# Matmul issue order in the two accumulation chains of the exact steps (`pair_chain` and `sum_chain`)

A Trainium2 kernel in raw Bass, reviewed for correctness before it was run.

## The reference

~~~python
import numpy as np
import jax
import jax.numpy as jnp
def _softmax(x, axis=-1):
    return jax.nn.softmax(x, axis=axis)
def _gelu(x):
    return jax.nn.gelu(x, approximate=True)
def _silu(x):
    return jax.nn.silu(x)
def _sigmoid(x):
    return jax.nn.sigmoid(x)
def _layernorm(x, axis=-1, eps=1e-05):
    m = jnp.mean(x, axis=axis, keepdims=True)
    v = jnp.var(x, axis=axis, keepdims=True)
    return (x - m) / jnp.sqrt(v + eps)
def _scatter_add(tgt, idx, src, axis=0):
    return tgt.at[idx].add(src)
def _segment_sum(src, seg, n):
    return jax.ops.segment_sum(src, seg, n)
kernel_name = 'mk_adaln_ffn_d1_seqx_r4_020e3a'
def setup_inputs(seed: int=0):
    np.random.seed(seed)
    _w = jnp.asarray
    def _rec_inputs():
        import jax
        import jax.numpy as jnp
        _rk = jax.random.key(seed)
        x = -1.394e-06 + 0.9999 * jax.random.normal(jax.random.fold_in(_rk, 1), (64, 64, 512), jnp.float32)
        _lenS = 64 - jax.random.randint(jax.random.fold_in(_rk, 7), (64,), 0, max(1, 64 // 4) + 1, jnp.int32)
        _lenS2 = 64 - jax.random.randint(jax.random.fold_in(_rk, 8), (64,), 0, max(1, 64 // 4) + 1, jnp.int32)
        cond_2048 = -0.00499425 + 1.0058 * jax.random.normal(jax.random.fold_in(_rk, 11), (64, 512), jnp.float32)
        return (x, cond_2048)
    x, cond_2048 = _rec_inputs()
    def _L0_cond_setup():
        import jax, jax.numpy as jnp
        import numpy as np
        B, T, D = (16, 128, 512)
        key = jax.random.key(seed)
        k0, k1, k2, k3 = jax.random.split(key, 4)
        scale = 1.0 / np.sqrt(D)
        return {'initial_state': jax.random.normal(k0, (B, D), jnp.float32), 'inputs': jax.random.normal(k1, (B, T, D), jnp.float32), 'W_ih': jax.random.normal(k2, (D, 3 * D), jnp.float32) * scale, 'W_hh': jax.random.normal(k3, (D, 3 * D), jnp.float32) * scale, 'b_ih': jnp.zeros((3 * D,), jnp.float32), 'b_hh': jnp.zeros((3 * D,), jnp.float32)}
    _L0_cond_all = _L0_cond_setup()
    _L0_cond_in = {k: v for k, v in _L0_cond_all.items() if k in ('W_ih', 'W_hh', 'b_ih', 'b_hh')}
    del _L0_cond_all
    def _L0_ffn_setup():
        import jax, jax.numpy as jnp
        import numpy as np
        FP8_MAX = 448.0
        GLOBAL_DIV = 448.0 * 6.0
        def _fp8(x):
            return x.astype(jnp.float8_e4m3fn).astype(jnp.float32)
        def _reorder_quantize_x(x, idx):
            scale = jnp.max(jnp.abs(x)) / GLOBAL_DIV
            xr = (x / scale)[:, idx]
            scale_x = jnp.max(jnp.abs(xr), axis=1, keepdims=True) / FP8_MAX
            qx = _fp8(xr / scale_x)
            return (qx, scale_x, scale)
        def _qlinear(qx, scale_x, scale, W, idx, out_idx=None):
            Wr = W[:, idx]
            w_scale = jnp.max(jnp.abs(Wr), axis=1, keepdims=True) / FP8_MAX
            qw = _fp8(Wr / w_scale)
            y = qx * scale_x @ (qw * w_scale).T * scale
            if out_idx is not None:
                y = y[:, out_idx]
            return y
        key = jax.random.key(seed)
        ks = jax.random.split(key, 6)
        B, S, H, I = (2, 256, 512, 1408)
        return {'x': jax.random.normal(ks[0], (B, S, H), jnp.float32), 'w_gate': jax.random.normal(ks[1], (I, H), jnp.float32) * 0.02, 'w_up': jax.random.normal(ks[2], (I, H), jnp.float32) * 0.02, 'w_down': jax.random.normal(ks[3], (H, I), jnp.float32) * 0.02, 'up_reorder_index': jax.random.permutation(ks[4], jnp.arange(H, dtype=jnp.int64)), 'down_reorder_index': jax.random.permutation(ks[5], jnp.arange(I, dtype=jnp.int64))}
    _L0_ffn_all = _L0_ffn_setup()
    _L0_ffn_in = {k: v for k, v in _L0_ffn_all.items() if k in ('w_gate', 'w_up', 'w_down', 'up_reorder_index', 'down_reorder_index')}
    del _L0_ffn_all
    return {'x': x, 'cond_2048': cond_2048, 'L0_cond_W_ih': _L0_cond_in['W_ih'], 'L0_cond_W_hh': _L0_cond_in['W_hh'], 'L0_cond_b_ih': _L0_cond_in['b_ih'], 'L0_cond_b_hh': _L0_cond_in['b_hh'], 'L0_ffn_w_gate': _L0_ffn_in['w_gate'], 'L0_ffn_w_up': _L0_ffn_in['w_up'], 'L0_ffn_w_down': _L0_ffn_in['w_down'], 'L0_ffn_up_reorder_index': _L0_ffn_in['up_reorder_index'], 'L0_ffn_down_reorder_index': _L0_ffn_in['down_reorder_index']}
def reference(x, cond_2048, L0_cond_W_ih, L0_cond_W_hh, L0_cond_b_ih, L0_cond_b_hh, L0_ffn_w_gate, L0_ffn_w_up, L0_ffn_w_down, L0_ffn_up_reorder_index, L0_ffn_down_reorder_index):
    import jax
    import jax.numpy as jnp
    def _L0_cond_ref(initial_state, inputs, W_ih, W_hh, b_ih, b_hh):
        import jax, jax.numpy as jnp
        import numpy as np
        B, T, D = (16, 128, 512)
        def cell(h, x):
            gi = x @ W_ih + b_ih
            gh = h @ W_hh + b_hh
            i_r, i_z, i_n = jnp.split(gi, 3, axis=-1)
            h_r, h_z, h_n = jnp.split(gh, 3, axis=-1)
            r = jax.nn.sigmoid(i_r + h_r)
            z = jax.nn.sigmoid(i_z + h_z)
            n = jnp.tanh(i_n + r * h_n)
            h_new = (1.0 - z) * n + z * h
            return (h_new, h_new)
        xs = jnp.swapaxes(inputs, 0, 1)
        _, hs = jax.lax.scan(cell, initial_state, xs)
        return jnp.swapaxes(hs, 0, 1)
    def _L0_ffn_ref(x, w_gate, w_up, w_down, up_reorder_index, down_reorder_index):
        import jax, jax.numpy as jnp
        import numpy as np
        FP8_MAX = 448.0
        GLOBAL_DIV = 448.0 * 6.0
        def _fp8(x):
            return x.astype(jnp.float8_e4m3fn).astype(jnp.float32)
        def _reorder_quantize_x(x, idx):
            scale = jnp.max(jnp.abs(x)) / GLOBAL_DIV
            xr = (x / scale)[:, idx]
            scale_x = jnp.max(jnp.abs(xr), axis=1, keepdims=True) / FP8_MAX
            qx = _fp8(xr / scale_x)
            return (qx, scale_x, scale)
        def _qlinear(qx, scale_x, scale, W, idx, out_idx=None):
            Wr = W[:, idx]
            w_scale = jnp.max(jnp.abs(Wr), axis=1, keepdims=True) / FP8_MAX
            qw = _fp8(Wr / w_scale)
            y = qx * scale_x @ (qw * w_scale).T * scale
            if out_idx is not None:
                y = y[:, out_idx]
            return y
        B, S, H = x.shape
        xf = x.reshape(B * S, H)
        qx, sx, sc = _reorder_quantize_x(xf, up_reorder_index)
        g = _qlinear(qx, sx, sc, w_gate, up_reorder_index, out_idx=down_reorder_index)
        u = _qlinear(qx, sx, sc, w_up, up_reorder_index, out_idx=down_reorder_index)
        t = jax.nn.silu(g) * u
        qt, st, sct = _reorder_quantize_x(t, down_reorder_index)
        y = _qlinear(qt, st, sct, w_down, down_reorder_index)
        return y.reshape(B, S, H)
    x = x + _L0_ffn_ref(_L0_cond_ref(cond_2048, x, L0_cond_W_ih, L0_cond_W_hh, L0_cond_b_ih, L0_cond_b_hh), L0_ffn_w_gate, L0_ffn_w_up, L0_ffn_w_down, L0_ffn_up_reorder_index, L0_ffn_down_reorder_index)
    return x
_drawn_inputs = setup_inputs
def setup_inputs(seed=0):
    import zlib
    import numpy as np
    out = dict(_drawn_inputs(seed))
    spreads = {'L0_cond_b_ih': (0.0, 0.8), 'L0_cond_b_hh': (0.0, 0.8)}
    factors = {'cond_2048': 8.0,
     'L0_cond_W_ih': 3.775,
     'L0_cond_W_hh': 7.742,
     'L0_ffn_w_gate': 3.531,
     'L0_ffn_w_up': 3.677,
     'L0_ffn_w_down': 3.524}
    for name, (base, spread) in spreads.items():
        noise = np.random.default_rng([zlib.crc32(name.encode()), seed]).standard_normal(out[name].shape)
        drawn = base * np.exp(spread * noise) if base else spread * noise
        out[name] = jnp.asarray(drawn.astype(out[name].dtype))
    for name, factor in factors.items():
        out[name] = (out[name] * factor).astype(out[name].dtype)
    return out
~~~

## The kernel before

This version passed the check below.

Parts that the change does not touch are left out, as marked.

~~~python
import struct
from contextlib import ExitStack
import concourse.bass as bass
from concourse import mybir
ALU = mybir.AluOpType
ACT = mybir.ActivationFunctionType
AX = mybir.AxisListType.X
F32 = mybir.dt.float32
BF16 = mybir.dt.bfloat16
F16 = mybir.dt.float16
I16 = mybir.dt.int16
I32 = mybir.dt.int32
P = 128
FP8_MAX = 448.0
FP8_MIN_NORMAL_EXP = -6
GRID_SHIFT = 20
GRID = float(2 ** GRID_SHIFT)
GRID_FLOOR = 1.5 * 2.0 ** (FP8_MIN_NORMAL_EXP + GRID_SHIFT)
EXP_MASK = 0x7F80
HALF_BIT = 0x0040
COUNT_SCALE = 1.0 / 16
EXACT = 6
FINE = 2
X_SUMS = 4
STAGES = (((0, 0), (0, 1)), ((2, 0),), ((1, 0), (1, 1)), ((3, 0),), ((2, 1),), ((3, 1),), ((4, 1),), ((5, 1),))
X_ORDER = (0, 2, 1, 3)
PIECE_TOP = 2.0 ** 10
PEAK_MIN = 2.0 ** -60
ROUND = 1.5 * 2.0 ** 23
COARSE = 2.0 ** 5
GRID_UP = ROUND * COARSE
GRID_ONE = ROUND
GRID_DOWN = ROUND / COARSE
EXP32_MASK = 0x7F800000
HIGH12_MASK = -4096
BK = 16
BUFS = 4
PAIR = 2
SK = 8
W3, WX, W1, W2, W0, W00 = range(6)
W_KINDS = 6
A0, A1, A2, A1H, A3, A2H = range(6)
A_KINDS = 6
LOW_ROWS = (A0, A1, A0, A0, A2, A2, A1H, A3)
LOW_LOADS = ((0, W3, 5), (5, W1, 3))
WHOLE_ROWS = (A0, A1)
WHOLE_LOAD = (W0, 2)
SUM_ROWS = (A1H, A2H, A0, A0, A1H, A0, A1H, A0)
SUM_LOADS = ((0, W2, 2), (2, W3, 6))
HIGH_ONE = 2.0 ** 15
EXP_LO, EXP_HI = -87.80000305175781, 88.72
LOG2E, LN2_HI, LN2_LO = 1.4426950216293335, 0.693359375, -0.00021219444170128554
EXP_POLY = (0.00019875691214110702, 0.001398199936375022, 0.008333452045917511, 0.04166579619050026, 0.1666666567325592, 0.5)
TANH_MAX = 7.998811721801758
TANH_NUM = (-2.7607683663038313e-16, 2.0001879384549948e-13, -8.604671836165423e-11, 5.122297253024044e-08, 1.4857223504805006e-05, 0.0006372619536705315, 0.004893524572253227)
TANH_DEN = (1.1982583600911312e-06, 0.00011853470641653985, 0.0022684347350150347, 0.0048935250379145145)
TANH_SMALL = 0.0003999999607913196
EL_OPS = 204
TEMPS = 24
# ... lines 60 to 64 left out
FIRST_PARTS = {first: halves(first) for first in (TANH_NUM[0], TANH_DEN[0])}
# ... lines 66 to 68 left out
def build(nc, x, cond, w_ih, w_hh, b_ih, b_hh, w_gate, w_up, w_down, up_idx, dn_idx, out):
    B, T, D = x.shape
    I = w_gate.shape[0]
    G3 = 3 * D
    KD = D // P
    KI = I // P
    HALF = D // 2
    NT = T * B // P
    NPAIR = T // 2
    BODY = 4
    CH = [(o, min(512, I - o)) for o in range(0, I, 512)]
    assert B == 64 and D == 512 and I % P == 0 and T % BODY == 0 and len(CH) == 3
    WS = COUNT_SCALE ** -1 / FP8_MAX ** 2
    ctx = ExitStack()
    with ctx:
        def sb(name, shape, dt=F32):
            return ctx.enter_context(nc.sbuf_tensor(name, shape, dt))
        def sem(name):
            return ctx.enter_context(nc.semaphore(name))
        psum = ctx.enter_context(nc.psum_tensor("psum", [P, 8, 512], F32))
        all_states = nc.dram_tensor("all_states", [T, B, D], F32, kind="Internal").ap()
        NCOL = 2 * KI + KD
        row_scratch = nc.dram_tensor("row_scratch", [KD + KI + NCOL, P], F32, kind="Internal").ap()
# ... lines 92 to 100 left out
        x_gates = nc.dram_tensor("x_gates", [T - EXACT, P, 3 * HALF], F32, kind="Internal").ap()
# ... lines 102 to 105 left out
        NBK = D // BK
        SUBS = BK // SK
        UC = G3 // 2 // 2
        OPERANDS = 4
        PB = P // BK
        Q = 32
        WHOLE_KINDS = len(WHOLE_ROWS)
        LOW_SEL = B - SK
        WHOLE_SEL = (WHOLE_KINDS - 1) * SK
        with ExitStack() as ex:
            def esb(name, shape, dt=F32):
                return ex.enter_context(nc.sbuf_tensor(name, shape, dt))
            ex_ident = esb("ex_ident", [P, P])
            w_rows = nc.dram_tensor("w_rows", [2 * NBK, SUBS * W_KINDS * SK, G3], F16, kind="Internal").ap()
# ... lines 120 to 130 left out
            PLAIN = EXACT - X_SUMS
            gates_plain = esb("gates_plain", [P, PLAIN, 2 * UC])
            X_PAIRS = (T - EXACT) // 2
            WINDOWS = EXACT - FINE
# ... lines 135 to 140 left out
            pieces = nc.dram_tensor("pieces", [X_SUMS + 1, A_KINDS, D, B], F16, kind="Internal").ap()
            low_a = esb("low_a", [P, 3, NBK, SUBS, B], F16)
            whole_a = esb("whole_a", [P, 2, NBK, B], F16)
            LOW_ROWS_IN = 16 * 2 * len(LOW_ROWS)
            FINE_ROWS_IN = LOW_ROWS_IN + 16 * 2 * SUBS * WHOLE_KINDS
            def esem(name):
                return ex.enter_context(nc.semaphore(name))
# ... lines 148 to 172 left out
            CUTS = 11
# ... lines 174 to 182 left out
            def load_whole(eng, operand, m, slot):
                for u in range(2):
                    for sub in range(SUBS):
                        for j, kind in enumerate(WHOLE_ROWS):
                            at = u * B + Q + (sub * WHOLE_KINDS + j) * SK
                            eng.dma_start(whole_a[at:at + SK, m],
                                          pieces[operand, kind].rearrange("(c s k) b -> s k c b", s=SUBS, k=SK)[sub]).then_inc(rows_of_in[slot], 16)
            def x_banks(rows, *gates):
                return psum[:, rows, :], [(psum[:, rz, 0:2 * HALF], psum[:, new, 0:HALF]) for rz, new in gates]
            WINDOW_BANKS = x_banks(6, (0, 1), (4, 5))
# ... lines 193 to 242 left out
            with ExitStack() as sx:
                def ssb(name, shape, dt=F32):
                    return sx.enter_context(nc.sbuf_tensor(name, shape, dt))
                def ssem(name):
                    return sx.enter_context(nc.semaphore(name))
                CHUNKS = 2 * KD
# ... lines 249 to 294 left out
                SCALE_LINKS = 7
                SPLIT_LINKS = 7
                with nc.Block() as block:
                    def write_kind(eng, n, kind, done):
                        rows = w_rows[n * PB:(n + 1) * PB].rearrange("q (s j k) n -> j (q s) k n", s=SUBS, j=W_KINDS)
                        eng.dma_start(rows[kind], split[:, n % 2, kind, :]).then_inc(done[n % 2], 16)
                    def cut_done(n, link):
                        return SPLIT_LINKS * n + SCALE_LINKS + 1 + link
# ... lines 303 to 364 left out
                    def _(v):
# ... lines 366 to 409 left out
                        for c in range(CHUNKS):
                            v.wait_ge(raw_in[c], 16)
                            nc.vector.tensor_reduce(mxs[:, c:c + 1], raw[:, c, :], AX, ALU.max, apply_absolute_value=True).then_inc(max_done, 1)
                        nc.vector.memset(peaks[:], 0.0).then_inc(pks, 1)
                        v.wait_ge(pks, 1)
                        v.wait_ge(x_max_in, 32)
                        nc.vector.tensor_reduce(peaks[0:B, 2:3], x_flat[0:B, 0:EXACT * D], AX, ALU.max, apply_absolute_value=True).then_inc(pks, 1)
                        nc.vector.tensor_reduce(peaks[B:2 * B, 3:4], x_flat[B:2 * B, 0:D], AX, ALU.max, apply_absolute_value=True).then_inc(pks, 1)
                        v.wait_ge(max_done, CHUNKS)
                        for m in range(2):
                            nc.vector.tensor_reduce(peaks[:, m:m + 1], mxs[:, m * KD:(m + 1) * KD], AX, ALU.max).then_inc(pks, 1)
                        v.wait_ge(pks, 5)
                        nc.vector.tensor_scalar(peaks[:, 3:4], peaks[:, 3:4], 1.0, None, ALU.max).then_inc(pks, 1)
                        v.wait_ge(peak_turned, 1)
                        link(nc.vector.tensor_reduce(peak[:], ps_k[0:OPERANDS, 0:P], AX, ALU.max))
                        link(nc.vector.tensor_scalar(peak[:], peak[:], PEAK_MIN, None, ALU.max))
                        link(nc.vector.tensor_scalar(power[:].bitcast(I32), peak[:].bitcast(I32), EXP32_MASK, None, ALU.bitwise_and))
                        link(nc.vector.memset(ones4[:], 1.0))
                        nc.vector.tensor_scalar(spread[:], ex_ident[0:OPERANDS, 0:OPERANDS], power[:], None, ALU.mult).then_inc(spread_ok, 1)
                        v.wait_ge(spread_mm, 1)
                        link(nc.vector.tensor_copy(pow_all[:], ps_k[:, P:P + OPERANDS]))
# ... lines 431 to 469 left out
                    def _(pe):
# ... lines 471 to 473 left out
                        pe.wait_ge(spread_ok, 1)
                        nc.tensor.matmul(ps_k[:, P:P + OPERANDS], ones4[:], spread[:], start=True, stop=True).then_inc(spread_mm, 1)
                        pe.wait_ge(x_max_in, 32)
                        for t, dst in enumerate(turned_x):
# ... lines 478 to 502 left out
            with ExitStack() as sx:
                def ssb(name, shape, dt=F32):
                    return sx.enter_context(nc.sbuf_tensor(name, shape, dt))
                def ssem(name):
                    return sx.enter_context(nc.semaphore(name))
# ... lines 508 to 519 left out
                COUNT_AT = 2
# ... lines 521 to 524 left out
                LATER = (2, 1, 3)
                SPLIT = A_KINDS * KD * B // 2
# ... lines 527 to 556 left out
                SEL_BANKS = (4, 5, 6)
                TURN_BANK = 7
                SELS = len(SEL_BANKS)
                FIRST = P // BK
                ps_a = [psum[:, TURN_BANK, j * P:(j + 1) * P] for j in range(2)]
                ps_a_both = psum[:, TURN_BANK, 0:2 * P]
                AHEAD = (0, BUFS)
                LOADED = 16 * 4
                WHOLE_LOADED = 16 * 2 * SUBS * 2
# ... lines 566 to 603 left out
                with nc.Block() as block:
                    @block.sync
                    def _(sp):
# ... lines 607 to 618 left out
                        def load(t, m, c, buf):
                            n = stage_of(t, m)
                            fine = len(STAGES[n]) == 2
                            sp.wait_ge(run_ok[1], emptied(t, m, c))
                            src = w_rows[bass.ds(c + m * NBK, 1)].rearrange("a r n -> r (a n)")
                            for part in range(2):
                                own = src[:, part * 2 * UC:(part + 1) * 2 * UC].rearrange("(s r) n -> s r n", s=SUBS)
                                for row, kind, kinds in LOW_LOADS if fine else SUM_LOADS:
                                    to = low_w[part * B + row * SK:part * B + (row + kinds) * SK, buf, :]
                                    sp.dma_start(to.rearrange("p (s n) -> p s n", s=SUBS),
                                                 own[:, kind * SK:(kind + kinds) * SK].rearrange("s r n -> r s n")).then_inc(w_in[buf], 16)
                                if fine:
                                    for sub in range(SUBS):
                                        kind, kinds = WHOLE_LOAD
                                        at = part * B + Q + sub * kinds * SK
                                        for bq in range(2):
                                            sp.dma_start(whole_w[at:at + kinds * SK, buf, :, bq, :],
                                                         own[sub, kind * SK:(kind + kinds) * SK].rearrange("r (h c) -> r h c", h=2)
                                                         ).then_inc(whole_in[buf], 16)
# ... lines 638 to 691 left out
                    def _(pool):
                        nc.gpsimd.memset(low_hot[:, 0, 0, 0:1], 0.0).then_inc(hot_ok, 1)
                        nc.gpsimd.iota(colno_i[:], pattern=[[P, KI]], base=0, channel_multiplier=1).then_inc(colno_ok, 1)
                        def make(t, m, c, buf, slot):
                            fine = t < FINE
                            if m == 1 and t > 0:
                                pool.wait_ge(placed, placed_by(t) + placed_for(t, c))
                                pool.wait_ge(placed_second, placed_by(t) + placed_for(t, c))
                            pool.wait_ge(hot_ok, block_no(t, m, c) + 1)
                            pool.wait_ge(run_ok[1], emptied(t, m, c))
                            if fine:
                                nc.gpsimd.tensor_tensor(
                                    whole_hot[:, buf].rearrange("p s k c -> p (s k) c"),
                                    whole_a[:, m, bass.ds(c, 1), :].to_broadcast([P, 2 * BK, B]),
                                    whole_mask[:].rearrange("p s k -> p (s k)").unsqueeze(2).to_broadcast([P, 2 * BK, B]),
                                    ALU.mult).then_inc(whole_ok, 1)
                                pool.wait_ge(whole_ok, fine_no(t, m, c) + 1)
                            nc.gpsimd.tensor_tensor(
                                low_hot[:, buf].rearrange("p (s k) b -> p s k b", s=SUBS),
                                low_a[:, slot, bass.ds(c, 1), :, :].rearrange("p a s b -> p (a s) b").unsqueeze(2).to_broadcast([P, SUBS, SK, B]),
                                sum_mask[:].unsqueeze(1).unsqueeze(3).to_broadcast([P, SUBS, SK, B]),
# ... lines 713 to 726 left out
                        for t in range(FINE, EXACT):
                            sum_blocks(pool, lambda c, buf: make(t, 1, c, buf, ROWS_H), FIRST)
                    def picked(n, rows):
                        return psum[rows, SEL_BANKS[n % SELS], 0:KD * B].rearrange("p (g b) -> p g b", b=B)
                    def pick_of(t, n):
                        return (n // 2, n % 2) if t < FINE else (n, 0)
                    @block.scalar
                    def _(a):
# ... lines 735 to 743 left out
                        def x_window(t):
# ... lines 745 to 752 left out
                            for n in steps:
                                take_out(a, n, WINDOW_BANKS)
                                if n + 2 in steps:
                                    place_bias(n + 2, WINDOW_BANKS)
                                if n % 2 == 0 and n // 2 + 1 in pairs:
                                    copy_rows(a, n // 2 + 1, WINDOW_BANKS)
                        def place(t):
# ... lines 760 to 768 left out
                        def bases(t):
                            def base(c, m):
                                for u in range(2):
                                    a.wait_ge(run_ok[u], block_no(t, m, c) - 1 + AHEAD[u])
                                    for bq in range(2):
                                        last = nc.scalar.activation(whole_w[u * B:u * B + Q, m, 1, bq, :],
                                                                    run[m][u][(2 + bq) * Q:(3 + bq) * Q, :], ACT.Copy, scale=1.0 / HIGH_ONE)
                                    last.then_inc(base_a[u], 1)
                            for m in range(2):
                                a.wait_ge(run_ok[1], emptied(t, m, 0))
                                for u in range(2):
                                    own = slice(u * B, u * B + Q)
                                    for bq in range(2):
                                        last = nc.scalar.activation(whole_w[own, m, 1, bq, :], zero_row[own, :], ACT.Copy)
                                    last.then_inc(base_a[u], 1)
                            pair_blocks(a, base, 1)
                        def x_one_hots(t):
                            def make(c, buf):
                                a.wait_ge(hot_ok, block_no(t, 0, c) + 1)
                                a.wait_ge(run_ok[1], emptied(t, 0, c))
                                for k in range(SK):
                                    last = nc.scalar.activation(low_hot[:, buf, k::SK, :],
                                                                low_a[:, ROWS_X2, bass.ds(c, 1), :, :].rearrange("p a s b -> p (a s) b"),
                                                                ACT.Copy, scale=sum_scale[:, k:k + 1])
                                last.then_inc(hot_ok, 1)
                            a.wait_ge(rows_of_in[ROWS_X2], LOW_ROWS_IN * (t - FINE + 1))
                            sum_blocks(a, make)
                        bases(0)
                        x_one_hots(2)
                        place(1)
                        bases(1)
                        a.wait_ge(run_ok[1], block_no(3, 0, 0) + BUFS)
                        for k in range(KD):
                            a.dma_start(w_x[:, k, :], w_ih[k * P:(k + 1) * P, :]).then_inc(w_x_in, 16)
                        x_one_hots(3)
                        for t in range(FINE, EXACT):
                            place(t)
                            x_window(t)
                        for buf in range(2):
                            a.wait_ge(x_stored[buf], 16 * X_PAIRS)
                    @block.tensor
                    def _(pe):
                        nc.tensor.matmul(psum[:, 0, 0:UC], zeros[:], zero_row[:], start=True, stop=True).then_inc(run_ok[1], BUFS)
                        def clear(t, m):
                            for u in range(2):
                                nc.tensor.matmul(run[m][u], zeros[:], zero_row[:], start=True, stop=True, skip_group_check=True)
                        def pair_chain(t):
                            rows = [slice(u * B, (u + 1) * B) for u in range(2)]
                            def add_whole(m, u, sign, kk):
                                for j in range(4):
                                    last = nc.tensor.matmul(run[m][u][j * Q:(j + 1) * Q, :], whole_hot[rows[u], m, sign, kk, j % 2 * Q:(j % 2 + 1) * Q],
                                                            whole_w[rows[u], m, j // 2, j % 2, :],
                                                            start=False, stop=True, skip_group_check=True)
                                return last
                            def add_low(m, u, kk):
                                for j in range(4):
                                    at = (kk // SK * 2 + j // 2) * UC
                                    nc.tensor.matmul(run[m][u][j * Q:(j + 1) * Q, :], low_hot[rows[u], m, kk, j % 2 * Q:(j % 2 + 1) * Q],
                                                     low_w[rows[u], m, at:at + UC],
                                                     start=False, stop=True, skip_group_check=True)
                            def term(m, kk):
                                for u in range(2):
                                    add_whole(m, u, 1, kk)
                                for u in range(2):
                                    add_low(m, u, kk)
                                for u in range(2):
                                    last = add_whole(m, u, 0, kk)
                                    if kk == BK - 1:
                                        last.then_inc(run_ok[u], 1)
                            with pe.Fori(0, NBK) as c:
                                for m in range(2):
                                    based = c * 2 + (fine_no(t, m, 0) + 1)
                                    w_ready = c * LOADED + (loaded_before(stage_of(t, m), m) + LOADED)
                                    whole_ready = c * WHOLE_LOADED + (t * NBK + 1) * WHOLE_LOADED
                                    hot_ready = c * 2 + (block_no(t, m, 0) + 2)
                                    for value in (based, w_ready, whole_ready, hot_ready):
                                        pe.compute_val(value)
                                    for u in range(2):
                                        pe.wait_ge(base_v[u], fine_no(t, m, 0) + 1)
                                        pe.wait_ge(base_v[u], based)
                                        pe.wait_ge(base_a[u], based)
                                    pe.wait_ge(w_in[m], w_ready)
                                    pe.wait_ge(whole_in[m], whole_ready)
                                    pe.wait_ge(hot_ok, hot_ready)
                                    for kk in range(BK):
                                        term(m, kk)
                        def sum_chain(t, m):
                            with pe.Fori(0, NBK // BUFS) as n:
                                for j in range(BUFS):
                                    buf = sum_buf(j)
                                    w_ready = n * LOADED + (loaded_before(stage_of(t, m), buf) + LOADED)
                                    hot_ready = n * BUFS + (block_no(t, m, j) + 2)
                                    for value in (w_ready, hot_ready):
                                        pe.compute_val(value)
                                    pe.wait_ge(hot_ok, block_no(t, m, 0) + 2)
                                    pe.wait_ge(w_in[buf], w_ready)
                                    pe.wait_ge(hot_ok, hot_ready)
                                    for kk in range(BK):
                                        for u in range(2):
                                            for half in range(2):
                                                own = slice(u * B, (u + 1) * B)
                                                at = (kk // SK * 2 + half) * UC
                                                last = nc.tensor.matmul(run[m][u][half * B:(half + 1) * B, :], low_hot[own, buf, kk, :], low_w[own, buf, at:at + UC],
                                                                        start=False, stop=True, skip_group_check=True)
                                            if kk == BK - 1:
                                                last.then_inc(run_ok[u], 1)
                        def turn(t):
                            if t == 1:
                                pe.wait_ge(later_cut, CUTS * len(LATER))
                            pe.wait_ge(state_ok, t)
                            need(pe, cut_h, CUTS * (t - 1))
                            for j in range(2):
                                last = nc.tensor.transpose(ps_a[j], state[:, j * P:(j + 1) * P], ex_ident[:])
                            last.then_inc(turned, 1)
                        def pick(t):
                            pe.wait_ge(cut_h, CUTS * t)
                            for n in range(places(t)):
                                group, whole = pick_of(t, n)
                                if whole:
                                    shift, kinds, pick_rows = WHOLE_SEL, WHOLE_ROWS, whole_sel[:, group]
                                else:
                                    shift, kinds, pick_rows = LOW_SEL, LOW_ROWS if t < FINE else SUM_ROWS, low_sel[:, group]
                                if n >= SELS:
                                    pe.wait_ge(placed, placed_by(t) + n - SELS + 1)
                                    pe.wait_ge(placed_second, placed_by(t) + n - SELS + 1)
                                for row, kind in enumerate(kinds):
                                    last = nc.tensor.matmul(psum[:, SEL_BANKS[n % SELS], 0:KD * B], pick_rows[:, shift - row * SK:shift - row * SK + P],
                                                            a_split[:, kind].rearrange("p g b -> p (g b)"),
                                                            start=row == 0, stop=row == len(kinds) - 1)
                                last.then_inc(selected, 1)
                        def x_window(t):
                            pe.wait_ge(w_x_in, 16 * KD)
                            pe.wait_ge(gates_ok[0], 2 * X_SUMS)
                            x_pairs(pe, window_of(t), w_x, WINDOW_BANKS)
                        for t in range(FINE):
                            if t > 0:
                                turn(t)
                                pick(t)
                            for m in range(2):
                                need(pe, gates_ok[m], (X_ORDER.index(t) if m == 0 else t) * 2)
                                clear(t, m)
                            pair_chain(t)
                            pe.wait_ge(gates_ok[0], 2 * X_ORDER.index(t) + 2)
                            clear(t + FINE, 0)
                            sum_chain(t + FINE, 0)
                        for t in range(FINE, EXACT):
                            turn(t)
                            pe.wait_ge(gates_ok[1], t * 2)
                            clear(t, 1)
                            pick(t)
                            sum_chain(t, 1)
                            x_window(t)
                    @block.vector
                    def _(v):
                        def cut_later():
                            n = [0]
                            def link(ins):
                                n[0] += 1
                                ins.then_inc(later_cut, 1)
                                v.wait_ge(later_cut, n[0])
                            for at, t in enumerate(LATER):
                                for _ in cut(v, link, turned_x[t], scale[:, 2:3], later_rest[0], later_rest[1],
                                             [later_split[at][:, kind] for kind in range(A_KINDS)]):
                                    pass
                                assert n[0] == CUTS * (at + 1)
                        def cut_state(t):
                            n = [CUTS * (t - 1)]
# ... lines 936 to 956 left out
                        def first_bases(t):
                            for m in range(2):
                                v.wait_ge(run_ok[1], emptied(t, m, 0))
                                for u in range(2):
                                    nc.vector.memset(whole_w[u * B:u * B + Q, m, 0, :, :], 0.0).then_inc(base_v[u], 1)
                        def next_base(t, m, c, u):
                            v.wait_ge(run_ok[u], block_no(t, m, c) - 1 + AHEAD[u])
                            for bq in range(2):
                                last = nc.vector.tensor_scalar(whole_w[u * B:u * B + Q, m, 0, bq, :], run[m][u][bq * Q:(bq + 1) * Q, :],
                                                               1.0 / HIGH_ONE, None, ALU.mult)
                            last.then_inc(base_v[u], 1)
                        def finish(work):
                            for _ in work:
                                pass
                        def count_columns():
# ... lines 972 to 979 left out
                            for lo, width, first, chunks in ((0, D, 0, KD), (D, I, KD, KI)):
                                link(nc.vector.tensor_copy(idx_f[:, 0:width], idx_b[:, lo:lo + width]))
                                for k in range(chunks):
                                    link(nc.vector.tensor_scalar(equal[:, 0:width], idx_f[:, 0:width], colno[:, k:k + 1], None,
                                                                 ALU.is_equal, ALU.add,
                                                                 accum_out=cnt[:, first + k:first + k + 1]))
                            link(nc.vector.tensor_scalar(cnt_s[:], cnt[:], COUNT_SCALE, None, ALU.mult))
                            nc.vector.tensor_scalar(used[:], cnt[:], 1.0, None, ALU.min).then_inc(cnt_ok, 1)
                        def chain_bases(t):
                            for c in range(1, NBK):
# ... lines 990 to 994 left out
                        def gate_values(t, m):
                            dst = gates_h[:] if m else gates_x[:, x_slot(t), :]
                            for u in range(2):
                                v.wait_ge(run_ok[u], block_no(t, m, NBK - 1) + 1 + AHEAD[u])
                                nc.vector.scalar_tensor_tensor(by_half(dst)[:, u], run[m][u].rearrange("p (g c) -> p g c", g=3), unscale[:, m:m + 1],
                                                               by_half(bias[:, m, :])[:, u], ALU.mult, ALU.add).then_inc(gates_ok[m], 1)
                        def alternate(one, other):
# ... lines 1002 to 1008 left out
                        def elementwise(t):
                            n = [0]
                            made = {}
                            def put(ins, name=None):
                                n[0] += 1
                                ins.then_inc(el, 1)
# ... lines 1015 to 1023 left out
                            NS = slice(2 * HALF, 3 * HALF)
                            T_ = [tmp[:, j, :] for j in range(TEMPS)]
                            streams = T_[0:6], T_[6:12]
                            r_gate, z_gate, pre, cl, x2, num, den, bh, bl, one_z, zh, inv_den = T_[12:24]
                            def sigmoid(gate, at, temps, name):
                                xx, nn, rr, poly, r2, power = temps
                                cols = slice(at * HALF, (at + 1) * HALF)
                                k = put(stt(xx, gi[:, cols], -1.0, gh[:, cols], ALU.mult, ALU.subtract))
                                yield
# ... lines 1033 to 1070 left out
                                after(k)
                                k = put(ts(poly, poly, 1.0, None, ALU.add))
                                yield
                                after(k)
# ... lines 1075 to 1082 left out
                            def rounded_sum(s_, p_, u_, v_, c, p_n, w, w_n):
# ... lines 1084 to 1101 left out
                                after(k)
                            def fma(dst, a, a_n, b, bh, bl, c, temps, name, done=None):
                                ah, al, p_, s_, u_, v_ = temps
                                after(a_n)
# ... lines 1106 to 1281 left out
        with ExitStack() as sx:
            def ssb(name, shape, dt=F32):
                return sx.enter_context(nc.sbuf_tensor(name, shape, dt))
            def ssem(name):
                return sx.enter_context(nc.semaphore(name))
# ... lines 1287 to 1314 left out
            with nc.Block() as block:
# ... lines 1316 to 1343 left out
                def _(v):
# ... lines 1345 to 1347 left out
                    def quantise_head(raw, mask, cols, scale_col, m, done, before):
                        need(v, q_ok, before)
                        nc.vector.tensor_tensor(masked[:, cols], raw, mask, ALU.mult).then_inc(masked_ok, 1)
                        v.wait_ge(masked_ok, done + 1)
                        nc.vector.tensor_reduce(wmx[:, m:m + 1], masked[:, cols], AX, ALU.max, apply_absolute_value=True).then_inc(wmx_ok, 1)
                        v.wait_ge(wmx_ok, done + 1)
                        nc.vector.tensor_scalar(scale_col, wmx[:, m:m + 1], WS, None, ALU.mult).then_inc(wscale_ok, 1)
                        nc.vector.reciprocal(winv[:, m:m + 1], wmx[:, m:m + 1]).then_inc(winv_ok, 1)
                        v.wait_ge(winv_ok, done + 1)
                        nc.vector.tensor_scalar(wsc[:, m, 0:1], winv[:, m:m + 1], FP8_MAX, None, ALU.mult).then_inc(max_ok, 1)
                        nc.vector.tensor_scalar(wsc[:, m, 1:2], winv[:, m:m + 1], FP8_MAX * GRID, None, ALU.mult).then_inc(max_ok, 1)
                    def quantise_tail(cols, done):
                        v.wait_ge(val_ok, 2 * (done + 1))
# ... lines 1361 to 1437 left out
        with ExitStack() as sx:
            def ssb(name, shape, dt=F32):
                return sx.enter_context(nc.sbuf_tensor(name, shape, dt))
            def ssem(name):
                return sx.enter_context(nc.semaphore(name))
# ... lines 1443 to 1534 left out
            FIRST_TURN = 8
            STEPS = T - EXACT
            FULL = STEPS // BODY
            ALL_PAIRS = STEPS // 2
            PAIRS = BODY // 2
# ... lines 1540 to 1558 left out
            with nc.Block() as block:
# ... lines 1560 to 1835 left out
                def _(v):
                    def state_max(t):
                        v.wait_ge(hm_ok, t + 1)
                        need(v, keep_ok, t)
                        nc.vector.tensor_reduce(hmx[:], hm, AX, ALU.max, apply_absolute_value=True).then_inc(hmx_ok, 1)
                        v.wait_ge(hmx_ok, t + 1)
                        nc.vector.reciprocal(hinv[:], hmx[:]).then_inc(hinv_ok, 1)
                        v.wait_ge(hinv_ok, t + 1)
                        nc.vector.tensor_scalar(hsc[:], hinv[:], FP8_MAX, None, ALU.mult).then_inc(hsc_ok, 1)
                        nc.vector.tensor_scalar(hscg[:], hinv[:], FP8_MAX * GRID, None, ALU.mult).then_inc(hsc_ok, 1)
                    def state_round(t):
                        v.wait_ge(hval_ok, 2 * (t + 1))
# ... lines 1848 to 1886 left out
                    def t_max(t):
                        v.wait_ge(t_ok, 3 * (t + 1))
                        need(v, keep_t, t)
                        nc.vector.tensor_reduce(mx[:], t_t, AX, ALU.max, apply_absolute_value=True).then_inc(tmx_ok, 1)
                        v.wait_ge(tmx_ok, t + 1)
                        nc.vector.reciprocal(inv[:], mx[:]).then_inc(tinv_ok, 1)
                        v.wait_ge(tinv_ok, t + 1)
                        nc.vector.tensor_scalar(sc[:], inv[:], FP8_MAX, None, ALU.mult).then_inc(tsc_ok, 1)
                        nc.vector.tensor_scalar(scg[:], inv[:], FP8_MAX * GRID, None, ALU.mult).then_inc(tsc_ok, 1)
                    def tile_work(t):
                        if live(t):
# ... lines 1898 to 1949 left out
_INS = ['x', 'cond_2048', 'L0_cond_W_ih', 'L0_cond_W_hh', 'L0_cond_b_ih', 'L0_cond_b_hh', 'L0_ffn_w_gate', 'L0_ffn_w_up',
        'L0_ffn_w_down', 'L0_ffn_up_reorder_index', 'L0_ffn_down_reorder_index']
def kernel(**inputs):
# ... lines 1953 to 1958 left out
    for name in _INS:
        a = _np.ascontiguousarray(inputs[name])
        arrays[f"in_{name}"] = a
        args.append(nc.dram_tensor(f"in_{name}", a.shape, _mybir.dt.from_np(a.dtype), kind="ExternalInput").ap())
    out = nc.dram_tensor("out_y", inputs['x'].shape, F32, kind="ExternalOutput").ap()
# ... lines 1964 to 1966 left out
~~~

## The change

The two halves `u` of each chain use different row halves of the PE array (partitions 0–63 and 64–127) and accumulate into different PSUM banks. The change puts `u` in the innermost loop, so that consecutive matmuls alternate between row groups and the next weight load can overlap the matmul in flight. Within each half the additions keep their order, and each half still raises `run_ok[u]` once per block, on its own last matmul.

~~~diff
--- before.py
+++ after.py
@@ -813,29 +813,30 @@
                             for u in range(2):
                                 nc.tensor.matmul(run[m][u], zeros[:], zero_row[:], start=True, stop=True, skip_group_check=True)
                         def pair_chain(t):
                             rows = [slice(u * B, (u + 1) * B) for u in range(2)]
-                            def add_whole(m, u, sign, kk):
+                            def add_whole(m, sign, kk):
+                                last = [None, None]
                                 for j in range(4):
-                                    last = nc.tensor.matmul(run[m][u][j * Q:(j + 1) * Q, :], whole_hot[rows[u], m, sign, kk, j % 2 * Q:(j % 2 + 1) * Q],
-                                                            whole_w[rows[u], m, j // 2, j % 2, :],
-                                                            start=False, stop=True, skip_group_check=True)
+                                    for u in range(2):
+                                        last[u] = nc.tensor.matmul(run[m][u][j * Q:(j + 1) * Q, :], whole_hot[rows[u], m, sign, kk, j % 2 * Q:(j % 2 + 1) * Q],
+                                                                   whole_w[rows[u], m, j // 2, j % 2, :],
+                                                                   start=False, stop=True, skip_group_check=True)
                                 return last
-                            def add_low(m, u, kk):
+                            def add_low(m, kk):
                                 for j in range(4):
-                                    at = (kk // SK * 2 + j // 2) * UC
-                                    nc.tensor.matmul(run[m][u][j * Q:(j + 1) * Q, :], low_hot[rows[u], m, kk, j % 2 * Q:(j % 2 + 1) * Q],
-                                                     low_w[rows[u], m, at:at + UC],
-                                                     start=False, stop=True, skip_group_check=True)
+                                    for u in range(2):
+                                        at = (kk // SK * 2 + j // 2) * UC
+                                        nc.tensor.matmul(run[m][u][j * Q:(j + 1) * Q, :], low_hot[rows[u], m, kk, j % 2 * Q:(j % 2 + 1) * Q],
+                                                         low_w[rows[u], m, at:at + UC],
+                                                         start=False, stop=True, skip_group_check=True)
                             def term(m, kk):
-                                for u in range(2):
-                                    add_whole(m, u, 1, kk)
-                                for u in range(2):
-                                    add_low(m, u, kk)
-                                for u in range(2):
-                                    last = add_whole(m, u, 0, kk)
-                                    if kk == BK - 1:
-                                        last.then_inc(run_ok[u], 1)
+                                add_whole(m, 1, kk)
+                                add_low(m, kk)
+                                last = add_whole(m, 0, kk)
+                                if kk == BK - 1:
+                                    for u in range(2):
+                                        last[u].then_inc(run_ok[u], 1)
                             with pe.Fori(0, NBK) as c:
                                 for m in range(2):
                                     based = c * 2 + (fine_no(t, m, 0) + 1)
                                     w_ready = c * LOADED + (loaded_before(stage_of(t, m), m) + LOADED)
@@ -863,16 +864,16 @@
                                     pe.wait_ge(hot_ok, block_no(t, m, 0) + 2)
                                     pe.wait_ge(w_in[buf], w_ready)
                                     pe.wait_ge(hot_ok, hot_ready)
                                     for kk in range(BK):
-                                        for u in range(2):
-                                            for half in range(2):
+                                        for half in range(2):
+                                            for u in range(2):
                                                 own = slice(u * B, (u + 1) * B)
                                                 at = (kk // SK * 2 + half) * UC
                                                 last = nc.tensor.matmul(run[m][u][half * B:(half + 1) * B, :], low_hot[own, buf, kk, :], low_w[own, buf, at:at + UC],
                                                                         start=False, stop=True, skip_group_check=True)
-                                            if kk == BK - 1:
-                                                last.then_inc(run_ok[u], 1)
+                                                if kk == BK - 1 and half == 1:
+                                                    last.then_inc(run_ok[u], 1)
                         def turn(t):
                             if t == 1:
                                 pe.wait_ge(later_cut, CUTS * len(LATER))
                             pe.wait_ge(state_ok, t)
~~~

## The check

The check is the build for the chip, then a run in the instruction-level simulator with its race detector on. The run must end, and the outputs must be finite and agree with the reference within bounds. The ways it can end:

A. it passes
B. a data race: two accesses to the same memory (SBUF, PSUM or DRAM) that nothing orders, a PSUM bank conflict among them
C. a semaphore race: a wait that different increments can meet, or an increment or clear that is not ordered with a wait and can change what the wait sees
D. deadlock or hang: instructions wait on each other for ever, whether the build finds the cycle, the simulator stops, or the run times out
E. NaN or inf turns up in an output or on the way
F. wrong values: finite, but they differ from the reference by more than the check allows
G. a read of memory that was never written or still holds another tile's data, or an access out of bounds
H. the build refuses the kernel: no space, an operand or instruction that the hardware rules do not allow, or a check of the builder such as low-precision accumulation
I. the chip stops the program with an error

## The review, before the run

The change only permutes TensorE instructions and moves the points where `run_ok` is raised. The risks are accumulation order, PSUM banks, and what `run_ok[0]` and `run_ok[1]` promise to other engines.

**Accumulation order.** In `pair_chain` the target is `run[m][u][j * Q:(j + 1) * Q, :]`. For one (m, u, j) the old order per `kk` was whole sign 1, low, whole sign 0. The new `term` calls `add_whole(m, 1, kk)`, `add_low(m, kk)`, `add_whole(m, 0, kk)`, which is the same sequence for every address. The arguments match the new signatures. In `sum_chain` each (u, half) still gets one addition per `kk`, in rising `kk`. The sums should be bit-identical.

**PSUM banks.** UC = 1536 / 4 = 384 fp32 columns, or 1536 bytes, so two `run` slices cannot share a 2 KiB bank. `WINDOW_BANKS`, `SEL_BANKS` and `TURN_BANK` take 0, 1, 4, 5, 6 and 7 while `run[1]` is live, which leaves banks 2 and 3 for it. The Trainium skill's PSUM page says that matmuls from different row tiles into one bank and quadrant collide. Here row half `u` always writes the bank of `run[m][u]`, so alternating halves also alternates banks. `start=False` is kept, so no written-bits are cleared.

**`run_ok` counts.** In `pair_chain`, `last[u]` ends as the j = 3 matmul of half `u`, and both increments occur once, at `kk == BK - 1`. In `sum_chain`, `kk == BK - 1 and half == 1` is true once per `u`. Each block therefore adds 1 to each semaphore, as before. The initial `then_inc(run_ok[1], BUFS)` and `AHEAD = (0, BUFS)` still fit: after zero-based block b the values are b + 1 and b + 1 + 4.

**What `run_ok[1]` promises.** Loads and one-hot builders overwrite rows of both halves after `wait_ge(run_ok[1], emptied(...))`. That needs u = 1 to issue the final matmul of the block. With `u` innermost, the last instruction is j = 3, u = 1 (or half = 1, u = 1), so this holds. The Trainium skill's TensorE page states that matmuls start and finish in program order, so the u = 0 reads are covered too.

**What `run_ok[0]` promises.** Its readers are `next_base`, `base` and `gate_values`. Each touches only `run[m][u]`, and the base writers only `whole_w[u * B:u * B + Q, ...]`. The increment sits on the last u = 0 matmul of the block. The only matmul of that block still outstanding is j = 3, u = 1, which reads rows 64–127 and writes the other bank. DVE and ACT may therefore read bank u = 0 and overwrite rows 0–31 safely. The wait `block_no(t, m, c) - 1 + AHEAD[u]` asks for block (m, c − 1), and PE cannot start block (m, c) before `base_v[u]` and `base_a[u]` reach `based`.

**Waits and deadlock.** No PE wait moved. All of them precede the `kk` loop, and nothing inside a block waits for `run_ok[0]` of that same block. A later `run_ok[0]` only narrows the lead of half 0. The `Fori` trip counts and `compute_val` values are untouched.

**Shapes and indices.** The weight slice `j % 2 * Q`, the moving slices `j // 2, j % 2`, and `at` are unchanged in both chains. Every slice was already used in the old order, so there is no new operand form, unwritten byte or extra memory.

**Least trusted place.** `last[u].then_inc(run_ok[u], 1)` now attaches an increment to `last[0]` after `last[1]` has already been emitted, inside a `Fori` body. The visible old code always attached to the newest instruction. The call is made on the instruction's own handle, so it should land on that matmul. A builder that rejects a late update would break it.

Chances: A 0.94, B 0.015, C 0.01, D 0.01, E 0.002, F 0.01, G 0.003, H 0.008, I 0.002.

Forecast: A.

## The result

The version passed the check. It also gave the right result on a Trainium2 chip.

## Which parts matter

Each of these was run through the same check:

- the change without its part at lines 817 to 837 (from `def add_whole(m, u, sign, kk):`) of the kernel before: passed the check
- the change without its part at lines 867 to 868 (from `for u in range(2):`) of the kernel before: passed the check
- the change without its part at lines 873 to 874 (from `if kk == BK - 1:`) of the kernel before: failed with a data race ("RaceCondition: Single-core race (core 0) / WRITE(low_hot) without proper synchronization with prior op READ(low_hot) which is PE instruction #24708, but this WRITE is only synchronized with PE instructions through #24707. / Prior Instruction I-4419 :  PE Matmult out=[dt.float32@psum_set+262144:[[4096, 64], [1, 384]]] in=[dt.float16@low_w_set+4224:[[6144, 64], [1, 384]], dt.float16@low_hot_set+3008:[[4096, 64], [1, 64]]] start_tensor_calc=False stop_tensor_calc=True tile_size=(64, 64) tile_position=(0, 64) ")

## Why

The change keeps every sum, every bank and every semaphore count as it was. It lets the two halves `u` take turns, which also moves the `run_ok[0]` increment later in the block.

**The increment in `sum_chain`.** This is the sensitive spot. With `u` innermost, the new line `if kk == BK - 1 and half == 1:` is true once per `u`. Each `run_ok[u]` therefore rises by one per block, on the last matmul of that half. The last matmul of the block is half 1, u = 1, and it carries the `run_ok[1]` increment.

Two runs decide how much this guard matters. With the new guard and the old loop order (lines 867 to 868 put back), the check passed. The guard is right in either nesting.

With the new loop order and the old guard (lines 873 to 874 put back), the check failed with a data race. At its old depth the `if` stands inside `for half`, after the loop over `u` has ended. Python then still holds u = 1, so `last.then_inc(run_ok[u], 1)` runs twice per block on `run_ok[1]` and never on `run_ok[0]`. The first of the two comes after half 0, with two matmuls of the block still to issue.

The tool message fits this:

- In `low_hot_set+3008` the row is 4096 elements, so the operand starts on partition 0, which is u = 0.
- With 64 columns per `kk`, 3008 / 64 = 47 = 2 * 16 + 15, which is buffer 2, kk = 15.
- `psum_set+262144` with rows of 4096 is partition 64, so half 1.
- `low_w_set+4224` agrees: 2 * 1536 + 3 * 384, where `at` is (15 // 8 * 2 + 1) * 384.

The named read is thus the half 1, u = 0 matmul at kk = 15. In the new order it directly follows the half 0, u = 1 matmul that carries the early increment. The message says the write is synchronised only through #24707, one before #24708.

Waits such as `a.wait_ge(run_ok[1], emptied(t, 0, c))` in front of a `low_hot` write rely on that count. The message does not name the engine of the write.

**The release of shared buffers.** Loads and one-hot writers touch rows of both halves, but of the two `run_ok` semaphores the printed ones wait on `run_ok[1]` alone. That rests on u = 1 issuing last and on matmuls completing in program order. In `pair_chain` the last matmul is j = 3, u = 1, and `last[1]` carries the increment. Putting `u` in the order 1, 0 would leave a u = 0 read after that increment; that was not run.

**The late increment in `pair_chain`.** `last[u].then_inc(run_ok[u], 1)` attaches to `last[0]` after `last[1]` was emitted. The whole version passed, so the builder accepts this. Of the memory that the chain's matmuls use, the printed waiters on `run_ok[0]` touch only `run[m][0]` and rows of half 0 in `whole_w`. The outstanding u = 1 matmul uses neither.

**Numerics.** For one (m, u, j) the order per `kk` is still sign 1, low, sign 0. In `sum_chain` each (u, half) still adds in rising `kk`. No sum is re-associated.

**Independence.** Leaving out the `pair_chain` part passed, and so did leaving out the loop swap in `sum_chain`, so neither chain relies on the other's new order.

**Not settled.** Nothing shows whether the interleaving is faster. The definitions of `run`, `emptied` and `sum_buf` are left out, so the exact block and buffer schedule is inferred. With the old guard `run_ok[0]` would also lack its increments, and `gate_values` waits on it for u = 0. That run stopped at the race, so a hang there was not run.

## On a chip

A simulator pass may leave open how adjacent row tiles behave when they truly overlap: the Trainium skill's PSUM page says two row tiles writing one bank and quadrant collide, or at small widths give silently wrong sums. Here each half appears to write its own bank, and the version gave the right result on a Trainium2 chip. Nothing shown tells how many chip runs were made.

## The review in hindsight

The forecast was right. The deciding step was the count in `sum_chain`: "`kk == BK - 1 and half == 1` is true once per `u`. Each block therefore adds 1 to each semaphore, as before." The second was that u = 1 must issue the last matmul, because, of the two `run_ok` semaphores, the loads and one-hot writers wait on `run_ok[1]` alone. In the failing run an increment of `run_ok[1]` came before the block's last reads, and the detector reported one of those reads.

The least trusted place was given as the late `last[u].then_inc(run_ok[u], 1)` in `pair_chain`. It turned out sound, as the review expected: the full version passes with it, and the run with that part left out passes too. Of the three parts tried, the one that could not be left out alone was the guard in `sum_chain`, which the review checked, correctly, in one sentence. Asking what the old `if` would mean under the swapped loops shows why it had to change: `u` is stuck at 1, so `run_ok[1]` gets two increments and `run_ok[0]` none.

The bank argument for `run[1]` (banks 2 and 3) was an inference, since the definition is left out. The failing run's message puts a u = 0, half 1 output at offset 0 of its row, which is bank 0. It does not name m, but instruction #24708 comes soon after the 24576 matmuls of the first `pair_chain`, which fits m = 0.

## What to carry to other kernels

When two nested loops are swapped, check every statement that hangs on the loop variables or on the last instruction emitted, above all semaphore increments: here the old guard under the new nesting raised one semaphore twice per block of `sum_chain` and the other not at all there. If one semaphore releases a buffer that several groups of instructions read, confirm that the last reader of all of them completes no later than the instruction carrying the increment. To check such a guard, count increments per semaphore per trip, and decode the operand offsets in a race message to find which matmul was left uncovered.
